# Second layer norm's statistics for the first twelve tiles moved into the end of the first FFN's expert loop; add-back issued earlier in each turn

A Trainium2 kernel in raw Bass, reviewed for correctness before it was run.

## The reference

~~~python
import numpy as np
import jax
import jax.numpy as jnp
def _softmax(x, axis=-1):
    return jax.nn.softmax(x, axis=axis)
def _gelu(x):
    return jax.nn.gelu(x, approximate=True)
def _silu(x):
    return jax.nn.silu(x)
def _sigmoid(x):
    return jax.nn.sigmoid(x)
def _layernorm(x, axis=-1, eps=1e-05):
    m = jnp.mean(x, axis=axis, keepdims=True)
    v = jnp.var(x, axis=axis, keepdims=True)
    return (x - m) / jnp.sqrt(v + eps)
def _scatter_add(tgt, idx, src, axis=0):
    return tgt.at[idx].add(src)
def _segment_sum(src, seg, n):
    return jax.ops.segment_sum(src, seg, n)
kernel_name = 'mk_macaron_d1_jaxref_r8_dc1da6'
def setup_inputs(seed: int=0):
    np.random.seed(seed)
    _w = jnp.asarray
    def _L0_attn_setup():
        import jax, jax.numpy as jnp
        import numpy as np
        HEAD_DIM = 64
        N_HEADS = 16
        BASE = 10000.0
        SCALES = (1.0, 4.0, 16.0)
        def _avg_cos_sin(T, head_dim, base, scales):
            pos = jnp.arange(T, dtype=jnp.float32)
            i = jnp.arange(head_dim // 2, dtype=jnp.float32)
            coss, sins = ([], [])
            for s in scales:
                freqs = 1.0 / (base * s) ** (2.0 * i / head_dim)
                ang = pos[:, None] * freqs[None, :]
                coss.append(jnp.cos(ang))
                sins.append(jnp.sin(ang))
            return (jnp.mean(jnp.stack(coss), 0), jnp.mean(jnp.stack(sins), 0))
        def _rope(x, cos, sin):
            xe = x[..., 0::2]
            xo = x[..., 1::2]
            re = xe * cos - xo * sin
            ro = xe * sin + xo * cos
            return jnp.stack([re, ro], axis=-1).reshape(x.shape)
        key = jax.random.key(seed)
        ks = jax.random.split(key, 5)
        B, T, D = (2, 256, 128)
        s = 1.0 / np.sqrt(D)
        return {'x': jax.random.normal(ks[0], (B, T, D), dtype=jnp.float32), 'Wq': jax.random.normal(ks[1], (D, N_HEADS * HEAD_DIM), dtype=jnp.float32) * s, 'Wk': jax.random.normal(ks[2], (D, N_HEADS * HEAD_DIM), dtype=jnp.float32) * s, 'Wv': jax.random.normal(ks[3], (D, N_HEADS * HEAD_DIM), dtype=jnp.float32) * s, 'Wo': jax.random.normal(ks[4], (N_HEADS * HEAD_DIM, D), dtype=jnp.float32) * s}
    _L0_attn_in = _L0_attn_setup()
    def _L0_ffn_setup():
        import jax, jax.numpy as jnp
        import numpy as np
        H, E, DFF = (128, 8, 512)
        key = jax.random.key(seed)
        ks = jax.random.split(key, 7)
        s = lambda *shape: 1.0 / np.sqrt(shape[-2] if len(shape) > 1 else shape[-1])
        x = jax.random.normal(ks[0], (2, 256, H), dtype=jnp.float32)
        Wr = jax.random.normal(ks[1], (H, E), dtype=jnp.float32) * (1.0 / np.sqrt(H))
        br = jnp.zeros((E,), dtype=jnp.float32)
        W1 = jax.random.normal(ks[2], (E, H, DFF), dtype=jnp.float32) * (1.0 / np.sqrt(H))
        b1 = jnp.zeros((E, DFF), dtype=jnp.float32)
        W2 = jax.random.normal(ks[3], (E, DFF, H), dtype=jnp.float32) * (1.0 / np.sqrt(DFF))
        b2 = jnp.zeros((E, H), dtype=jnp.float32)
        return {'x': x, 'Wr': Wr, 'br': br, 'W1': W1, 'b1': b1, 'W2': W2, 'b2': b2}
    _L0_ffn_in = _L0_ffn_setup()
    _d = {'L0_attn_x': _L0_attn_in['x'], 'L0_attn_Wq': _L0_attn_in['Wq'], 'L0_attn_Wk': _L0_attn_in['Wk'], 'L0_attn_Wv': _L0_attn_in['Wv'], 'L0_attn_Wo': _L0_attn_in['Wo'], 'L0_ffn_Wr': _L0_ffn_in['Wr'], 'L0_ffn_br': _L0_ffn_in['br'], 'L0_ffn_W1': _L0_ffn_in['W1'], 'L0_ffn_b1': _L0_ffn_in['b1'], 'L0_ffn_W2': _L0_ffn_in['W2'], 'L0_ffn_b2': _L0_ffn_in['b2']}
    _x0 = _d['L0_attn_x']
    _d['L0_attn_x'] = jax.random.normal(jax.random.fold_in(jax.random.key(seed), 1), (16, 256, 128), dtype=_x0.dtype)
    del _x0
    return _d
def reference(L0_attn_x, L0_attn_Wq, L0_attn_Wk, L0_attn_Wv, L0_attn_Wo, L0_ffn_Wr, L0_ffn_br, L0_ffn_W1, L0_ffn_b1, L0_ffn_W2, L0_ffn_b2):
    def _L0_attn_ref(x, Wq, Wk, Wv, Wo):
        import jax, jax.numpy as jnp
        import numpy as np
        HEAD_DIM = 64
        N_HEADS = 16
        BASE = 10000.0
        SCALES = (1.0, 4.0, 16.0)
        def _avg_cos_sin(T, head_dim, base, scales):
            pos = jnp.arange(T, dtype=jnp.float32)
            i = jnp.arange(head_dim // 2, dtype=jnp.float32)
            coss, sins = ([], [])
            for s in scales:
                freqs = 1.0 / (base * s) ** (2.0 * i / head_dim)
                ang = pos[:, None] * freqs[None, :]
                coss.append(jnp.cos(ang))
                sins.append(jnp.sin(ang))
            return (jnp.mean(jnp.stack(coss), 0), jnp.mean(jnp.stack(sins), 0))
        def _rope(x, cos, sin):
            xe = x[..., 0::2]
            xo = x[..., 1::2]
            re = xe * cos - xo * sin
            ro = xe * sin + xo * cos
            return jnp.stack([re, ro], axis=-1).reshape(x.shape)
        B, T, D = x.shape
        H, hd = (N_HEADS, HEAD_DIM)
        q = (x @ Wq).reshape(B, T, H, hd).transpose(0, 2, 1, 3)
        k = (x @ Wk).reshape(B, T, H, hd).transpose(0, 2, 1, 3)
        v = (x @ Wv).reshape(B, T, H, hd).transpose(0, 2, 1, 3)
        cos, sin = _avg_cos_sin(T, hd, BASE, SCALES)
        q = _rope(q, cos, sin)
        k = _rope(k, cos, sin)
        scale = 1.0 / np.sqrt(hd).astype(np.float32)
        attn = jax.nn.softmax(jnp.einsum('bhqd,bhkd->bhqk', q, k) * scale, axis=-1)
        out = jnp.einsum('bhqk,bhkd->bhqd', attn, v)
        out = out.transpose(0, 2, 1, 3).reshape(B, T, H * hd)
        return out @ Wo
    def _L0_ffn_ref(x, Wr, br, W1, b1, W2, b2):
        import jax, jax.numpy as jnp
        import numpy as np
        H, E, DFF = (128, 8, 512)
        B, S, Hd = x.shape
        n_exp = W1.shape[0]
        xt = x.reshape(-1, Hd)
        logits = xt @ Wr + br
        probs = jax.nn.softmax(logits, axis=-1)
        gate = jnp.max(probs, axis=-1)
        idx = jnp.argmax(probs, axis=-1)
        h1 = jnp.maximum(jnp.einsum('th,ehf->etf', xt, W1) + b1[:, None, :], 0.0)
        ye = jnp.einsum('etf,efh->eth', h1, W2) + b2[:, None, :]
        onehot = jax.nn.one_hot(idx, n_exp, dtype=xt.dtype)
        y = jnp.einsum('te,eth->th', onehot, ye) * gate[:, None]
        return y.reshape(B, S, Hd)
    x = L0_attn_x
    x = x + 0.5 * _L0_ffn_ref(_layernorm(x, axis=-1), L0_ffn_Wr, L0_ffn_br, L0_ffn_W1, L0_ffn_b1, L0_ffn_W2, L0_ffn_b2)
    x = x + _L0_attn_ref(_layernorm(x, axis=-1), L0_attn_Wq, L0_attn_Wk, L0_attn_Wv, L0_attn_Wo)
    x = x + 0.5 * _L0_ffn_ref(_layernorm(x, axis=-1), L0_ffn_Wr, L0_ffn_br, L0_ffn_W1, L0_ffn_b1, L0_ffn_W2, L0_ffn_b2)
    return x
_drawn_inputs = setup_inputs
def setup_inputs(seed=0):
    import zlib
    import numpy as np
    out = dict(_drawn_inputs(seed))
    spreads = {'L0_ffn_br': (0.0, 0.1), 'L0_ffn_b1': (0.0, 0.271), 'L0_ffn_b2': (0.0, 0.1)}
    factors = {}
    for name, (base, spread) in spreads.items():
        noise = np.random.default_rng([zlib.crc32(name.encode()), seed]).standard_normal(out[name].shape)
        drawn = base * np.exp(spread * noise) if base else spread * noise
        out[name] = jnp.asarray(drawn.astype(out[name].dtype))
    for name, factor in factors.items():
        out[name] = (out[name] * factor).astype(out[name].dtype)
    return out
~~~

## The kernel before

This version passed the check below.

Parts that the change does not touch are left out, as marked.

~~~python
from contextlib import ExitStack
import concourse.bass as bass
from concourse import mybir
F32 = mybir.dt.float32
F32R = mybir.dt.float32r
I32 = mybir.dt.int32
U32 = mybir.dt.uint32
ALU = mybir.AluOpType
ACT = mybir.ActivationFunctionType
AX = mybir.AxisListType
P = 128
BATCH, SEQ, D = 16, 256, 128
HEADS, HEAD = 16, 64
EXPERTS, DFF = 8, 512
TILES = BATCH * SEQ // P
QT = SEQ // P
PARTS = 2
PT = TILES // PARTS
NGP = PT + EXPERTS
NG = PARTS * NGP
FC = DFF // P
HALF = HEADS // 2
PAIRS = HALF // 2
EPS = 1e-5
ROW = 4
RING = 4
C_ID, C_LOW, C_ONE = 0, P, 2 * P
C_ROPE = 3 * P
C_DESC = C_ROPE + 4 * QT * HEAD
C_THR = C_DESC + EXPERTS
C_TIX = C_THR + PT
C_ALL = C_TIX + NGP
def constants():
    import numpy as np
    f = np.float32
    c = np.zeros((P, C_ALL), f)
# ... lines 37 to 59 left out
def macaron_kernel(nc, x, wq, wk, wv, wo, wr, br, w1, b1, w2, b2, consts, out):
    x_t = x.rearrange("b (n p) d -> p (b n) d", p=P)
    out_t = out.rearrange("b (n p) d -> p (b n) d", p=P)
    grouped_x = [nc.dram_tensor(f"grouped_x{k}", [NGP * P, D], F32).ap() for k in range(PARTS)]
    grouped_y = [nc.dram_tensor(f"grouped_y{k}", [NGP * P, D], F32).ap() for k in range(PARTS)]
    with ExitStack() as ctx:
        def sb(name, shape, dt=F32):
            return ctx.enter_context(nc.sbuf_tensor(name, shape, dt))
        def sem(name):
            return ctx.enter_context(nc.semaphore(name))
        bank = [ctx.enter_context(nc.psum_tensor(f"bank{n}", [P, 512], F32)) for n in range(8)]
        con = sb("con", [P, C_ALL])
        X = sb("X", [P, TILES, D])
        XN = sb("XN", [P, TILES, D])
# ... lines 74 to 85 left out
        Wo = sb("Wo", [P, HEADS // 2, D])
        stats = sb("stats", [P, TILES, 6])
        mv = sb("mv", [P, TILES, 2])
        ln = sb("ln", [P, 6, TILES])
        rstd = ln[:, 5, :]
        XNT = sb("XNT", [P, 2, ROW * P])
        R = sb("R", [P, 8, TILES * EXPERTS])
        small = sb("small", [P, 12, TILES])
        first_le = sb("first_le", [P, PARTS, NGP, EXPERTS - 1])
        expert_f = sb("expert_f", [P, NG])
        expert_of = sb("expert_of", [P, NG], I32)
        place = sb("place", [P, TILES], U32)
        half_gate = sb("half_gate", [P, TILES])
        XG = sb("XG", [P, RING, D])
        XT_hi = sb("XT_hi", [P, 2, P], F32R)
# ... lines 101 to 103 left out
        HT = shared[:, 2 * DFF:4 * DFF].rearrange("p (r c t) -> p r c t", r=2, c=FC)
        Y = sb("Y", [P, RING, D])
# ... lines 106 to 114 left out
        V = sb("V", [P, 2, QT, 512])
# ... lines 116 to 118 left out
        E = sb("E", [P, 4, QT, SEQ])
        W1_raw = (E[:, :, :, :].rearrange("p r t s -> p (r t s)"), V[:, :, :, :].rearrange("p h t s -> p (h t s)"))
        W1_HALF = EXPERTS * DFF // 2
        ET = sb("ET", [P, 2, QT * SEQ])
        OT = shared[:, :].rearrange("p (j s) -> p j s", j=HEADS // 2)
# ... lines 124 to 152 left out
        def ffn_sems(n):
# ... lines 154 to 177 left out
            s.y_stored = [sem(f"f{n}_y_stored{r}") for r in range(RING)]
            s.gathered = [sem(f"f{n}_gathered{r}") for r in range(TILES // ROW)]
            s.added = sem(f"f{n}_added")
            s.measured = sem(f"f{n}_measured")
            return s
        ffn = [ffn_sems(0), ffn_sems(1)]
        ln2_var = sem("ln2_var")
        ln2_sqrt = sem("ln2_sqrt")
        xn_set = sem("xn_set")
        xT_mm = sem("xT_mm")
# ... lines 188 to 210 left out
        LOGIT_BANK, X_BANK = 6, (0, 7)
        def ffn_load_store(sp, s):
# ... lines 213 to 220 left out
            for part in range(PARTS):
# ... lines 222 to 226 left out
                else:
                    with sp.Fori(first, first + behind // RING) as q:
                        for r in range(RING):
                            load(part, q * RING + r, r, q * RING + (r - RING + 1))
                            store(part - 1, q * RING + (r - behind), r)
                with sp.Fori(first + behind // RING, first + NGP // RING) as q:
                    for r in range(RING):
                        load(part, q * RING + r, r, q * RING + (r - RING + 1))
                        store(part, q * RING + (r - behind), r)
            for j in range(NG - behind, NG):
                store(PARTS - 1, j, j % RING)
        def ffn_tensor(pe, s, n):
# ... lines 239 to 259 left out
            def expert(r):
                return pe.snap(experts[r % RING], min_val=0, max_val=EXPERTS - 1)
            def slot(q, r, w1=True, th=True, tx=True, w2=True, ahead=True):
                j, p = q * RING + r, r % 2
                if w1:
# ... lines 265 to 301 left out
            for j in range(RING):
                slot(0, j, th=j >= 1, w2=j >= 2)
            with pe.Fori(1, NG // RING - 1) as q:
                for r in range(RING):
                    slot(q, r)
            for r in range(RING):
                slot(NG // RING - 1, r, tx=r < 2, ahead=r < RING - 1)
            slot(NG // RING, 0, w1=False, tx=False)
            slot(NG // RING, 1, w1=False, th=False, tx=False)
        def turn_rows(pe, s, g):
            pe.wait_ge(s.normed, ROW * (g + 1))
# ... lines 313 to 317 left out
        def rank(pe, s, part):
            pe.wait_ge(s.onehot, part + 1)
            cols = slice(part * PT * EXPERTS, (part + 1) * PT * EXPERTS)
            pe.matmul(bank[3][:, cols], lower, R[:, 3, cols], start=True, stop=True)
            pe.matmul(bank[4][:, cols], ones_sq, R[:, 3, cols], start=True, stop=True).then_inc(s.ranked, 1)
        def logits(pe, s, g):
            pe.wait_ge(s.turned_out, g + 1)
            for k in range(ROW):
                t = g * ROW + k
                mm = pe.matmul(bank[LOGIT_BANK][:, t * EXPERTS:(t + 1) * EXPERTS], XNT[:, g % 2, k * P:(k + 1) * P],
                               Wr[:, :], start=True, stop=True)
            mm.then_inc(s.logits, 1)
        def of_part(part):
            return slice(part * PT, (part + 1) * PT)
        def act_sqrt(act, sl, var_ready, count, sqrt_ready):
            act.wait_ge(var_ready, count)
            act.activation(ln[:, 1, sl], ln[:, 0, sl], ACT.Sqrt).then_inc(sqrt_ready, 1)
        def turned_out(act, s, g):
            act.wait_ge(s.turned, g + 1)
            if g >= 2:
                act.wait_ge(s.logits, g - 1)
            act.activation(XNT[:, g % 2, :], bank[g % 2][:, :], ACT.Copy).then_inc(s.turned_out, 1)
        def ffn_scalar(act, s, n):
            for part in range(PARTS):
                if part == 1 or n == 0:
                    act_sqrt(act, of_part(part), s.var_ready, part + 1, s.sqrt_ready)
                    for g in range(part * PT // ROW, (part + 1) * PT // ROW):
                        turned_out(act, s, g)
                if part == 0 and n == 0:
                    act.wait_ge(w1_in, 16 * 2)
                    for k in range(2):
                        act.activation(W1_hi[:, k * W1_HALF:(k + 1) * W1_HALF], W1_raw[k], ACT.Copy
                                       ).then_inc(w1_hi_set, 1)
                cols = slice(part * PT * EXPERTS, (part + 1) * PT * EXPERTS)
                act.wait_ge(s.shifted, part + 1)
                act.activation(R[:, 4, cols], R[:, 1, cols], ACT.Exp).then_inc(s.exped, 1)
            def copy_x(j, p):
                act.wait_ge(s.xt_mm, j + 1)
                if not (isinstance(j, int) and j < 2):
                    act.wait_ge(s.h_mm, j - 1)
                act.activation(XT_hi[:, p, :], bank[X_BANK[p]][:, 0:P], ACT.Copy).then_inc(s.xt_hi_out, 1)
            def slot(j, p, xt=True):
                act.wait_ge(s.h_mm, j + 1)
                if not (isinstance(j, int) and j < 2):
                    act.wait_ge(s.ht_mm, j - 1)
                act.activation(Hs[:, p, :], bank[1 + p][:, :], ACT.Copy).then_inc(s.h_out, 1)
                if xt:
                    copy_x(j + 2, p)
            copy_x(0, 0)
            copy_x(1, 1)
            slot(0, 0)
            slot(1, 1)
            with act.Fori(1, NG // 2 - 1) as q:
                for p in range(2):
                    slot(q * 2 + p, p)
            slot(NG - 2, 0, xt=False)
            slot(NG - 1, 1, xt=False)
        def norm_stats(dve, sl, s_var, s_sqrt, count):
            link(dve, dve.tensor_scalar(ln[:, 0, sl], mv[:, sl, 1], EPS, None, ALU.add))
            dve.drain().then_inc(s_var, 1)
            dve.wait_ge(s_sqrt, count)
            link(dve, dve.reciprocal(ln[:, 2, sl], ln[:, 1, sl]))
            link(dve, dve.tensor_tensor(ln[:, 3, sl], ln[:, 0, sl], ln[:, 2, sl], ALU.mult))
            link(dve, dve.tensor_tensor(ln[:, 4, sl], ln[:, 1, sl], ln[:, 3, sl], ALU.add))
            link(dve, dve.tensor_scalar(ln[:, 3, sl], ln[:, 4, sl], 0.5, None, ALU.mult))
            link(dve, dve.reciprocal(rstd[:, sl], ln[:, 3, sl]))
        def row_stats(dve, part):
            for t in range(part * PT, (part + 1) * PT):
                if t % 8 == 0:
                    dve.wait_ge(x_in[t // 8], 16)
                ins = dve.bn_stats(stats[:, t, :], X[:, t, :])
            link(dve, ins)
        def aggregate(dve, tiles):
            for t in tiles:
                ins = dve.bn_aggr(mv[:, t, :], stats[:, t, :])
            link(dve, ins)
        def normalise(dve, s, tiles):
            for t in tiles:
                dve.tensor_scalar(XN[:, t, :], X[:, t, :], mv[:, t, 0:1], rstd[:, t:t + 1],
                                  ALU.subtract, ALU.mult).then_inc(s.normed, 1)
        def split_w1(dve, n):
            dve.wait_ge(w1_in, 16 * 2 * (n + 1))
            dve.wait_ge(w1_hi_set, 2)
            for k in range(2):
                cols = slice(k * W1_HALF, (k + 1) * W1_HALF)
                dve.tensor_tensor(W1_lo[:, cols], W1_raw[k], W1_hi[:, cols].bitcast(F32), ALU.subtract
                                  ).then_inc(w1_lo_set, 1)
        def ffn_vector(dve, s, n):
            if n == 0:
                for part in range(PARTS):
                    row_stats(dve, part)
                    if part == 1:
                        route(dve, s, n, 0)
                    aggregate(dve, range(part * PT, (part + 1) * PT))
                    norm_stats(dve, of_part(part), s.var_ready, s.sqrt_ready, part + 1)
                    normalise(dve, s, range(part * PT, (part + 1) * PT))
                split_w1(dve, n)
                route(dve, s, n, 1)
            else:
                dve.wait_ge(wo_added, BATCH)
                for t in range(TILES - QT, TILES):
                    ins = dve.bn_stats(stats[:, t, :], X[:, t, :])
                link(dve, ins)
                aggregate(dve, range(TILES - QT, TILES))
                norm_stats(dve, of_part(1), s.var_ready, s.sqrt_ready, 2)
                normalise(dve, s, range(PT, TILES))
                split_w1(dve, n)
                route(dve, s, n, 1)
            multiply(dve, s, n)
        def route(dve, s, n, part):
# ... lines 428 to 440 left out
            desc = con[:, C_DESC:C_DESC + EXPERTS].unsqueeze(1).to_broadcast(full)
            sl = of_part(part)
            cols = slice(part * PT * EXPERTS, (part + 1) * PT * EXPERTS)
            lg, sh, cand, oh, ex, cnt, inc, exc = (R[:, k, cols] for k in range(8))
            mx, cm, se = (small[:, k, sl] for k in range(3))
# ... lines 446 to 474 left out
            dve.tensor_copy(place[:, sl], place_f).then_inc(s.placed, 1)
            tiles = slice(part * NGP, (part + 1) * NGP)
            le = [P, NGP, EXPERTS - 1]
            link(dve, dve.tensor_tensor(first_le[:, part, :, :], upto[:, 0:EXPERTS - 1].unsqueeze(1).to_broadcast(le),
# ... lines 479 to 484 left out
            link(dve, dve.tensor_scalar(half_gate[:, sl], gate, 0.5, None, ALU.mult))
        def add_back(dve, s, t):
            row = slice(t, t + 1) if isinstance(t, int) else bass.ds(t, 1)
            dve.scalar_tensor_tensor(out=X[:, row, :].squeeze(1), in0=XN[:, row, :].squeeze(1),
                                     scalar=half_gate[:, row], in1=X[:, row, :].squeeze(1),
                                     op0=ALU.mult, op1=ALU.add).then_inc(s.added, 1)
        def multiply(dve, s, n):
            dve.wait_ge(s.routed, PARTS)
            experts = [dve.alloc_register(f"dve_f{n}_expert{r}") for r in range(RING)]
            def load_expert(q, r):
                dve.reg_load(experts[r % RING], expert_of[0:1, bass.ds(q * RING + r, 1)])
            def expert(r):
                return dve.snap(experts[r % RING], min_val=0, max_val=EXPERTS - 1)
            def relu(q, r, ahead=True):
                j, p = q * RING + r, r % 2
                e = expert(r)
                dve.wait_ge(s.ht_mm, j + 1)
                if not (isinstance(j, int) and j < 2):
                    dve.wait_ge(s.y_mm, j - 1)
                for c in range(FC):
                    ins = dve.tensor_scalar(HT[:, p, c, :], bank[3 + p][:, c * P:(c + 1) * P],
                                            b1_col[:, bass.ds(e * FC + c, 1)], 0.0, ALU.add, ALU.max)
                ins.then_inc(s.ht_out, 1)
                if ahead:
                    load_expert(q, r + 1)
            def x_lo(j, r):
                dve.wait_ge(s.xt_hi_out, j + 1)
                if not (isinstance(j, int) and j < 2):
                    dve.wait_ge(s.h_mm, j - 1)
                dve.tensor_tensor(XT_lo[:, r % 2, :], bank[X_BANK[r % 2]][:, 0:P], XT_hi[:, r % 2, :].bitcast(F32),
                                  ALU.subtract).then_inc(s.xt_lo_out, 1)
            def add_b2(j, r, stores):
                e = expert(r)
                dve.wait_ge(s.y_mm, j + 1)
                if stores is not None:
                    dve.wait_ge(s.y_stored[r], stores * 16)
                dve.tensor_tensor(Y[:, r, :], bank[5 + r % 2][:, 0:D], b2_all[:, bass.ds(e * D, D)],
                                  ALU.add).then_inc(s.y_out, 1)
            load_expert(0, 0)
            for j in range(3):
                x_lo(j, j)
            for j in range(RING):
                relu(0, j)
                x_lo(j + 3, j + 3)
                if j >= 1:
                    add_b2(j - 1, j - 1, None)
            last = NG // RING - 1
            back = NG // RING - PT // RING
            def turn(q, groups, end=False):
                for r in range(RING):
                    relu(q, r, ahead=not (end and r == RING - 1))
                    if not end or r + 3 < RING:
                        x_lo(q * RING + (r + 3), r + 3)
                    add_b2(q * RING + (r - 1), (r - 1) % RING, q if r else q - 1)
                    if groups:
                        t = (q - back) * RING + r
                        add_back(dve, s, t)
                        if n == 0:
                            dve.wait_ge(s.added, t + 1)
                            dve.bn_stats(stats[:, bass.ds(t, 1), :].squeeze(1),
                                         X[:, bass.ds(t, 1), :].squeeze(1)).then_inc(s.measured, 1)
            for first, end, groups in ((1, back, ()), (back, back + PT // RING // 2, (0, 1)),
                                       (back + PT // RING // 2, last, (2, 3))):
                for g in groups:
                    dve.wait_ge(s.gathered[g], 16 * ROW)
                with dve.Fori(first, end) as q:
                    turn(q, groups)
            turn(last, True, end=True)
            add_b2(NG - 1, RING - 1, NG // RING - 1)
        def ffn_gpsimd(pool, s, n):
            for part in range(PARTS):
                pool.wait_ge(s.placed, part + 1)
                if n == 0 and part == 0:
                    pool.wait_ge(zero_fill, 16 * PARTS)
                for t in range(part * PT, (part + 1) * PT):
                    pool.indirect_dma_start(out=grouped_x[part], out_offset=bass.IndirectOffsetOnAxis(ap=place[:, t:t + 1], axis=0),
                                            in_=XN[:, t, :], in_offset=None).then_inc(s.scattered[part], 16)
            if n == 0:
                pool.wait_ge(attn_w_in, 16 * 7)
                pool.tensor_copy(w_hi[:, :, :], w_raw[:, :, :]).then_inc(w_hi_set, 1)
                pool.wait_ge(w_hi_set, 1)
                pool.tensor_tensor(w_lo[:, :, :], w_raw[:, :, :], w_hi[:, :, :].bitcast(F32),
                                   ALU.subtract).then_inc(w_lo_set, 1)
            results_stored(pool, s, 0)
            for t in range(PT):
                gather(pool, s, t)
            if n == 1:
                results_stored(pool, s, 1)
                for t in range(PT, TILES):
                    gather(pool, s, t)
        def results_stored(pool, s, part):
            for r in range(RING):
                pool.wait_ge(s.y_stored[r], 16 * (part + 1) * (NGP // RING))
            pool.wait_ge(s.scattered[part], 16 * PT)
        def gather(pool, s, t):
            pool.indirect_dma_start(out=XN[:, t, :], out_offset=None, in_=grouped_y[t // PT],
                                    in_offset=bass.IndirectOffsetOnAxis(ap=place[:, t:t + 1], axis=0)
                                    ).then_inc(s.gathered[t // ROW], 16)
        WO_BANK, LAST_WO_BANK, TX_BANK = 6, 7, 0
        ACT_PROBS = (0, 8, 10)
        REST_AT = 1 + PT // 4
        V_AT = ((4, 5), (6, 7))
        PROB_LAG, TURN_LAG, PV_LAG = 2, 3, 4
        def behind(b, h, lag):
            return (b - 1, h - lag + HEADS) if h < lag else (b, h - lag)
        def pe_turn_x(pe, b, first=False):
            pe.wait_ge(xn_set, b + 1)
            if not first:
                pe.wait_ge(v_set, 4 * b - 1)
            for t in range(QT):
                mm = pe.transpose(bank[TX_BANK][:, t * P:(t + 1) * P], xn[:, t, :], ident)
            mm.then_inc(xT_mm, 1)
        def pe_project(pe, tau, half, m):
            kind, t = m // QT, m % QT
            bk = m % 2
# ... lines 600 to 704 left out
        def attention_tensor(pe):
# ... lines 706 to 711 left out
            pe_batch(pe, 0, first=True)
            with pe.Fori(1, BATCH - 1) as b:
                pe_batch(pe, b)
            pe_batch(pe, BATCH - 1, last=True)
# ... lines 716 to 738 left out
        def act_et(act, b, h, first=False):
            act.wait_ge(et_mm, HEADS * b + h + 1)
            if not first:
                act.wait_ge(pv_mm, HEADS * b + h - 1)
            act.activation(ET[:, h % 2, :], bank[4 + h % 2][:, :], ACT.Copy).then_inc(et_set, 1)
        def act_exp(act, b, h, first=False):
            act.wait_ge(max_set, HEADS * b + h + 1)
            if not first:
                act.wait_ge(et_mm, HEADS * b + h - 3)
            for t in range(QT):
                ins = act.activation(E[:, h % 4, t, :], bank[2 + h % 2][:, t * SEQ:(t + 1) * SEQ], ACT.Exp,
                                     bias=negmax[:, h % 2, t:t + 1], accum_out=total[:, h % 2, t:t + 1])
            ins.then_inc(exp_set, 1)
        def act_prob(act, b, h):
            act.wait_ge(recip_set, HEADS * b + h + 1)
            for t in range(QT):
                ins = act.activation(E[:, h % 4, t, :], E[:, h % 4, t, :], ACT.Copy, scale=recip[:, h % 2, t:t + 1])
            ins.then_inc(prob_act_set, 1)
        def act_batch(act, b, first=False, last=False):
            for half in range(2):
                prep = not (last and half == 1)
                tau = 2 * b + half + 1
                tgt = 1 - half
                for i in range(HALF):
                    h = HALF * half + i
                    if last and half == 1 and i > HALF - PT // ROW:
                        turned_out(act, ffn[1], i - (HALF - PT // ROW) - 1)
                    if i == 0 or i == 3:
                        act_hi(act, 2 * b + half, half, 2 if i == 0 else 3)
                    if prep and i >= 6:
                        act_hi(act, tau, tgt, i - 6)
                    if h % 2 == 0 and not (first and h < PV_LAG + 2):
                        eb, eh = behind(b, h, PV_LAG + 2)
                        act_ot(act, eb, eh // 2, first=first)
                    if not (first and h < 1):
                        act_exp(act, *behind(b, h, 1), first=first and h < 5)
                    if not (first and h < TURN_LAG):
                        act_et(act, *behind(b, h, TURN_LAG), first=first and h - TURN_LAG < 2)
                    if (h - PROB_LAG) % HEADS in ACT_PROBS and not (first and h < PROB_LAG):
                        act_prob(act, *behind(b, h, PROB_LAG))
                    if prep and i in V_AT[half]:
                        act_v(act, tau, tgt, V_AT[half].index(i))
                    if half == 0 and i == 6 and not last:
                        act_x_hi(act, b + 1)
                    if last and half == 1 and i == 1:
                        act_sqrt(act, of_part(0), ffn[1].var_ready, 1, ffn[1].sqrt_ready)
        def attention_scalar(act):
            act_sqrt(act, of_part(0), ln2_var, 1, ln2_sqrt)
            act_x_hi(act, 0)
            for t in range(QT):
                act_v(act, 0, 0, t)
            for j in range(PAIRS - 2):
                act_hi(act, 0, 0, j)
            act_batch(act, 0, first=True)
            with act.Fori(1, REST_AT) as b:
                act_batch(act, b)
            act_sqrt(act, of_part(1), ln2_var, 2, ln2_sqrt)
            act.activation(ln[:, 4, 0:1], ones[:, 0:1], ACT.Exp)
            with act.Fori(REST_AT, BATCH - 1) as b:
                act_batch(act, b)
            act_batch(act, BATCH - 1, last=True)
            for h in range(HEADS, HEADS + PV_LAG + 1):
                if h == HEADS:
                    turned_out(act, ffn[1], PT // ROW - 1)
                    act_exp(act, BATCH - 1, HEADS - 1)
                if h % 2 == 0:
                    act_ot(act, BATCH - 1, (h - PV_LAG - 2) // 2)
                if h - TURN_LAG < HEADS:
                    act_et(act, BATCH - 1, h - TURN_LAG)
        def dve_xn(dve, b, first=False):
            if not first:
                dve.wait_ge(xT_mm, b)
            for t in range(QT):
                tile = b * QT + t
                ins = dve.tensor_scalar(xn[:, t, :], X[:, bass.ds(tile, 1), :].squeeze(1) if not isinstance(b, int) else X[:, tile, :],
                                        mv[:, bass.ds(tile, 1), 0:1].squeeze(1), rstd[:, bass.ds(tile, 1)],
                                        ALU.subtract, ALU.mult)
            ins.then_inc(xn_set, 1)
        def dve_x_lo(dve, b):
            dve.wait_ge(xT_hi_set, b + 1)
            dve.tensor_tensor(xT_lo[:, :], bank[TX_BANK][:, 0:SEQ], xT_hi[:, :].bitcast(F32),
                              ALU.subtract).then_inc(xT_lo_set, 1)
        def dve_rope(dve, n, half, m, first=False):
            kind, t = m // QT, m % QT
            dve.wait_ge(proj_mm, 6 * n + m + 1)
            if not (first and m < 2):
                dve.wait_ge(rot_set, 4 * n + m - 1)
            src = bank[m % 2][:, :]
            pb = m % 2
            dve.tensor_tensor(rot_u[:, pb, :].rearrange("p (h d) -> p h d", d=HEAD),
                              src.rearrange("p (h d) -> p h d", d=HEAD),
                              table(kind, 0, t).unsqueeze(1).to_broadcast([P, HALF, HEAD]), ALU.mult)
            dve.tensor_tensor(rot_w[:, pb, :].rearrange("p (h j d) -> p h j d", j=2, h=HALF)[:, :, ::-1, :],
                              src.rearrange("p (h j d) -> p h j d", j=2, h=HALF),
                              table(kind, 1, t).rearrange("p (j d) -> p j d", j=2).unsqueeze(1)
                              .to_broadcast([P, HALF, 2, HEAD // 2]), ALU.mult).then_inc(rope_w, 1)
        def dve_lo(dve, n, half, j):
            dve.wait_ge(qk_hi_set, 4 * n + j + 1)
            dve.tensor_tensor(qk_lo[:, half, j, :, :], bank[6][:, :].rearrange("p (k s) -> p k s", k=2),
                              qk_hi[:, half, j, :, :].bitcast(F32), ALU.subtract).then_inc(qk_lo_set, 1)
        def dve_max(dve, b, h):
            dve.wait_ge(score_mm, HEADS * b + h + 1)
            dve.tensor_reduce(negmax[:, h % 2, :], bank[2 + h % 2][:, :].rearrange("p (t s) -> p t s", t=QT),
                              AX.X, ALU.max, negate=True).then_inc(max_set, 1)
# ... lines 843 to 855 left out
                              ALU.add).then_inc(wo_added, 1)
        def dve_measure(dve, b):
            dve.wait_ge(wo_added, b + 1)
            for t in range(QT):
                row = bass.ds(b * QT + t, 1)
                dve.bn_stats(stats[:, row, :].squeeze(1), X[:, row, :].squeeze(1)).then_inc(ffn[1].measured, 1)
        def dve_batch(dve, b, first=False, last=False, rest=False):
            for half in range(2):
                prep = not (last and half == 1)
                tau = 2 * b + half + 1
                tgt = 1 - half
                for i in range(HALF):
                    h = HALF * half + i
                    if i == 0 or (i == 4 and half == 0):
                        dve_lo(dve, 2 * b + half, half, 2 if i == 0 else 3)
                    if prep and i >= 6:
                        dve_lo(dve, tau, tgt, i - 6)
                    if not (first and h < PROB_LAG):
                        dve_prob(dve, *behind(b, h, PROB_LAG))
                    if i == 4 and half == 1:
                        dve_lo(dve, 2 * b + half, half, 3)
                    dve_max(dve, b, h)
                    if half == 0 and i == 5 and not first:
                        dve_wo(dve, b - 1)
                    if half == 0 and i == 4 and not last:
                        dve_xn(dve, b + 1)
                    if prep and i < 4:
                        dve_rope(dve, tau, tgt, i)
                    if half == 0 and i == 6 and not last:
                        dve_x_lo(dve, b + 1)
                    if half == 0 and i == 7 and not first:
                        dve_measure(dve, b - 1)
                    if last and half == 1 and i == 1:
                        dve.wait_ge(ffn[1].measured, PT)
                        aggregate(dve, range(PT))
                        norm_stats(dve, of_part(0), ffn[1].var_ready, ffn[1].sqrt_ready, 1)
                    if last and half == 1 and i == 2:
                        dve.wait_ge(turn_mm, 4 * 2 * BATCH)
                    if last and half == 1 and 2 <= i < 2 + PT // ROW:
                        normalise(dve, ffn[1], range((i - 2) * ROW, (i - 1) * ROW))
                    if half == 1 and i >= 4 and rest:
                        t = PT + (b - 1) * 4 + (i - 4)
                        add_back(dve, ffn[0], t)
                        dve.wait_ge(ffn[0].added, t + 1)
                        dve.bn_stats(stats[:, bass.ds(t, 1), :].squeeze(1),
                                     X[:, bass.ds(t, 1), :].squeeze(1)).then_inc(ffn[0].measured, 1)
        def attention_vector(dve):
            dve.wait_ge(ffn[0].measured, PT)
            aggregate(dve, range(PT))
            norm_stats(dve, of_part(0), ln2_var, ln2_sqrt, 1)
            dve_xn(dve, 0, first=True)
            dve_x_lo(dve, 0)
            for m in range(4):
                dve_rope(dve, 0, 0, m, first=True)
            for j in range(PAIRS - 2):
                dve_lo(dve, 0, 0, j)
            dve_batch(dve, 0, first=True)
            for g in range(PT // ROW, TILES // ROW):
                dve.wait_ge(ffn[0].gathered[g], 16 * ROW)
            with dve.Fori(1, REST_AT) as b:
                dve_batch(dve, b, rest=True)
            dve.wait_ge(ffn[0].measured, TILES)
            aggregate(dve, range(PT, TILES))
            norm_stats(dve, of_part(1), ln2_var, ln2_sqrt, 2)
            with dve.Fori(REST_AT, BATCH - 1) as b:
                dve_batch(dve, b)
            dve_batch(dve, BATCH - 1, last=True)
            for h in range(HEADS - PROB_LAG, HEADS):
                dve_prob(dve, BATCH - 1, h)
            dve.wait_ge(ffn[1].measured, TILES - QT)
            route(dve, ffn[1], 1, 0)
            aggregate(dve, range(PT, TILES - QT))
            dve_wo(dve, BATCH - 1, last=True)
            dve.wait_ge(wo_added, BATCH)
        def pool_rot(pool, n, m):
            pool.wait_ge(rope_w, 4 * n + m + 1)
            if m == 0 and not (isinstance(n, int) and n == 0):
                pool.wait_ge(turn_mm, 4 * n)
            pool.tensor_tensor(rot[:, m // QT, m % QT, :], rot_u[:, m % 2, :], rot_w[:, m % 2, :],
                               ALU.add).then_inc(rot_set, 1)
        def attention_gpsimd(pool):
            pool.wait_ge(ffn[0].added, PT)
            for m in range(4):
                pool_rot(pool, 0, m)
            results_stored(pool, ffn[0], 1)
            for n in range(1, 3):
                for m in range(4):
                    pool_rot(pool, n, m)
                for t in range(PT + (n - 1) * PT // 2, PT + n * PT // 2):
                    gather(pool, ffn[0], t)
            with pool.Fori(3, 2 * BATCH) as n:
                for m in range(4):
                    pool_rot(pool, n, m)
        def load_w1(sp):
            for k in range(2):
                sp.dma_start(W1_raw[k].rearrange("p (e f) -> p e f", e=EXPERTS // 2),
                             w1[k * EXPERTS // 2:(k + 1) * EXPERTS // 2].rearrange("e p f -> p e f")).then_inc(w1_in, 16)
        @block.sync
        def _(sp):
            sp.dma_start(con[:, :], consts).then_inc(con_in, 16)
            for g in range(4):
                sp.dma_start(X[:, 8 * g:8 * g + 8, :], x_t[:, 8 * g:8 * g + 8, :]).then_inc(x_in[g], 16)
            sp.dma_start(Wr[:, :], wr).then_inc(small_in, 16)
            sp.dma_start(br_all[:, :], br.rearrange("(a e) -> a e", a=1).to_broadcast([P, EXPERTS])).then_inc(small_in, 16)
            sp.dma_start(b1_rows[:, :], b1.rearrange("e (c p) -> (e c) p", p=P)).then_inc(small_in, 16)
            sp.dma_start(b2_all[:, :], b2.rearrange("(a e) d -> a (e d)", a=1).to_broadcast([P, EXPERTS * D])
                         ).then_inc(small_in, 16)
            sp.wait_ge(const_set, 1)
            for k in range(PARTS):
                sp.dma_start(grouped_x[k].rearrange("(n p) d -> p n d", p=P),
                             zero[:, :].unsqueeze(1).to_broadcast([P, NGP, D])).then_inc(zero_fill, 16)
# ... lines 967 to 976 left out
            ffn_load_store(sp, ffn[1])
            for g in range(TILES // ROW):
                sp.wait_ge(ffn[1].added, ROW * (g + 1))
                sp.dma_start(out_t[:, ROW * g:ROW * g + ROW, :], X[:, ROW * g:ROW * g + ROW, :]).then_inc(out_done, 16)
            sp.wait_ge(out_done, 16 * (TILES // ROW))
        @block.tensor
        def _(pe):
# ... lines 984 to 993 left out
        def _(dve):
# ... lines 995 to 998 left out
            ffn_vector(dve, ffn[1], 1)
            for t in range(PT, TILES):
                if t % ROW == 0:
                    dve.wait_ge(ffn[1].gathered[t // ROW], 16 * ROW)
                add_back(dve, ffn[1], t)
        @block.gpsimd
        def _(pool):
# ... lines 1006 to 1010 left out
def kernel(L0_attn_x, L0_attn_Wq, L0_attn_Wk, L0_attn_Wv, L0_attn_Wo, L0_ffn_Wr, L0_ffn_br, L0_ffn_W1, L0_ffn_b1,
           L0_ffn_W2, L0_ffn_b2):
    import numpy as np
    import concourse.bacc as bacc
    from concourse.bass_utils import run_bass_kernel_spmd
    arrays = {
# ... lines 1017 to 1023 left out
    args = [nc.dram_tensor(name, a.shape, mybir.dt.from_np(a.dtype), kind="ExternalInput").ap()
            for name, a in arrays.items()]
    out = nc.dram_tensor("out_0", (BATCH, SEQ, D), F32, kind="ExternalOutput").ap()
# ... lines 1027 to 1030 left out
~~~

## The change

The second layer norm's statistics for the first tiles are finished inside the first FFN's expert loop, so attention can begin normalising at once. Twelve tiles (`PT - RING`) are aggregated before the last turn, while the expert pipeline still has four groups to go. ScalarE takes the matching square root between its loop and its last slots. The other twenty tiles join the later statistics at `REST_AT`, and `add_back` is issued ahead of `add_b2` so that its completion is covered before `bn_stats` needs it.

~~~diff
--- before.py
+++ after.py
@@ -366,11 +366,15 @@
             copy_x(0, 0)
             copy_x(1, 1)
             slot(0, 0)
             slot(1, 1)
-            with act.Fori(1, NG // 2 - 1) as q:
+            with act.Fori(1, NG // 2 - 2) as q:
                 for p in range(2):
                     slot(q * 2 + p, p)
+            if n == 0:
+                act_sqrt(act, slice(0, PT - RING), ln2_var, 1, ln2_sqrt)
+            slot(NG - 4, 0)
+            slot(NG - 3, 1)
             slot(NG - 2, 0, xt=False)
             slot(NG - 1, 1, xt=False)
         def norm_stats(dve, sl, s_var, s_sqrt, count):
             link(dve, dve.tensor_scalar(ln[:, 0, sl], mv[:, sl, 1], EPS, None, ALU.add))
@@ -534,12 +538,13 @@
                 for r in range(RING):
                     relu(q, r, ahead=not (end and r == RING - 1))
                     if not end or r + 3 < RING:
                         x_lo(q * RING + (r + 3), r + 3)
+                    t = (q - back) * RING + r
+                    if groups:
+                        add_back(dve, s, t)
                     add_b2(q * RING + (r - 1), (r - 1) % RING, q if r else q - 1)
                     if groups:
-                        t = (q - back) * RING + r
-                        add_back(dve, s, t)
                         if n == 0:
                             dve.wait_ge(s.added, t + 1)
                             dve.bn_stats(stats[:, bass.ds(t, 1), :].squeeze(1),
                                          X[:, bass.ds(t, 1), :].squeeze(1)).then_inc(s.measured, 1)
@@ -548,8 +553,12 @@
                 for g in groups:
                     dve.wait_ge(s.gathered[g], 16 * ROW)
                 with dve.Fori(first, end) as q:
                     turn(q, groups)
+            if n == 0:
+                dve.wait_ge(s.measured, PT - RING)
+                aggregate(dve, range(PT - RING))
+                norm_stats(dve, slice(0, PT - RING), ln2_var, ln2_sqrt, 1)
             turn(last, True, end=True)
             add_b2(NG - 1, RING - 1, NG // RING - 1)
         def ffn_gpsimd(pool, s, n):
             for part in range(PARTS):
@@ -782,18 +791,17 @@
                         act_x_hi(act, b + 1)
                     if last and half == 1 and i == 1:
                         act_sqrt(act, of_part(0), ffn[1].var_ready, 1, ffn[1].sqrt_ready)
         def attention_scalar(act):
-            act_sqrt(act, of_part(0), ln2_var, 1, ln2_sqrt)
             act_x_hi(act, 0)
             for t in range(QT):
                 act_v(act, 0, 0, t)
             for j in range(PAIRS - 2):
                 act_hi(act, 0, 0, j)
             act_batch(act, 0, first=True)
             with act.Fori(1, REST_AT) as b:
                 act_batch(act, b)
-            act_sqrt(act, of_part(1), ln2_var, 2, ln2_sqrt)
+            act_sqrt(act, slice(PT - RING, TILES), ln2_var, 2, ln2_sqrt)
             act.activation(ln[:, 4, 0:1], ones[:, 0:1], ACT.Exp)
             with act.Fori(REST_AT, BATCH - 1) as b:
                 act_batch(act, b)
             act_batch(act, BATCH - 1, last=True)
@@ -899,11 +907,8 @@
                         dve.wait_ge(ffn[0].added, t + 1)
                         dve.bn_stats(stats[:, bass.ds(t, 1), :].squeeze(1),
                                      X[:, bass.ds(t, 1), :].squeeze(1)).then_inc(ffn[0].measured, 1)
         def attention_vector(dve):
-            dve.wait_ge(ffn[0].measured, PT)
-            aggregate(dve, range(PT))
-            norm_stats(dve, of_part(0), ln2_var, ln2_sqrt, 1)
             dve_xn(dve, 0, first=True)
             dve_x_lo(dve, 0)
             for m in range(4):
                 dve_rope(dve, 0, 0, m, first=True)
@@ -914,10 +919,10 @@
                 dve.wait_ge(ffn[0].gathered[g], 16 * ROW)
             with dve.Fori(1, REST_AT) as b:
                 dve_batch(dve, b, rest=True)
             dve.wait_ge(ffn[0].measured, TILES)
-            aggregate(dve, range(PT, TILES))
-            norm_stats(dve, of_part(1), ln2_var, ln2_sqrt, 2)
+            aggregate(dve, range(PT - RING, TILES))
+            norm_stats(dve, slice(PT - RING, TILES), ln2_var, ln2_sqrt, 2)
             with dve.Fori(REST_AT, BATCH - 1) as b:
                 dve_batch(dve, b)
             dve_batch(dve, BATCH - 1, last=True)
             for h in range(HEADS - PROB_LAG, HEADS):
~~~

## The check

The check is the build for the chip, then a run in the instruction-level simulator with its race detector on. The run must end, and the outputs must be finite and agree with the reference within bounds. The ways it can end:

A. it passes
B. a data race: two accesses to the same memory (SBUF, PSUM or DRAM) that nothing orders, a PSUM bank conflict among them
C. a semaphore race: a wait that different increments can meet, or an increment or clear that is not ordered with a wait and can change what the wait sees
D. deadlock or hang: instructions wait on each other for ever, whether the build finds the cycle, the simulator stops, or the run times out
E. NaN or inf turns up in an output or on the way
F. wrong values: finite, but they differ from the reference by more than the check allows
G. a read of memory that was never written or still holds another tile's data, or an access out of bounds
H. the build refuses the kernel: no space, an operand or instruction that the hardware rules do not allow, or a check of the builder such as low-precision accumulation
I. the chip stops the program with an error

## The review, before the run

Sizes: TILES=32, PT=16, NGP=24, NG=48, RING=4, `back`=8, `last`=11.

**Which tiles attention needs early.** Batch b normalises batch b+1, and the `rest=True` loop runs b=1..4. The last `dve_xn` before the second statistics is therefore batch 5, which reads tiles 10 and 11. Twelve tiles are exactly enough. The later calls cover 12..31 in `aggregate`, `norm_stats` and the sqrt alike. Safe.

**Measured counts.** Turns 8, 9 and 10 produce t=0..11, so `wait_ge(s.measured, PT - RING)` asks for 12 and 12 arrive. The last turn adds 13..16, and attention's rest loop brings the count to TILES before the second aggregate. Safe.

**add_back moved earlier.** It reads `XN`, `half_gate` and `X`. Groups 0..3 are awaited in `gathered` before the loops that use them. `add_b2` touches only `Y`, a PSUM bank and `b2_all`, so the swap creates no hazard. `wait_ge(s.added, t + 1)` still precedes `bn_stats`. Computing `t` in the loop with no groups only builds an unused expression.

**ln and mv reuse.** The first layer norm's readers of `mv` and `rstd` are earlier on VectorE, and VectorE has since passed the `link` waits on its own later steps in `route`, which cover them. The two slices, 0:12 and 12:32, do not overlap. `ln2_var` and `ln2_sqrt` still reach 1 and then 2 in order. Safe.

**ScalarE slot coverage.** `Fori(1, 22)` runs slots 2..43. The explicit slots 44 and 45 follow, then 46 and 47 with `xt=False`. Every slot runs once, and `copy_x` covers 0..47. The counts are right; the position of the new handshake is what needs tracing.

**The handshake, which deserves the least trust.** ScalarE executes `act_sqrt(act, slice(0, PT - RING), ln2_var, 1, ln2_sqrt)` after slot 43. That begins with `act.wait_ge(var_ready, count)`, which holds all later ScalarE work. Slot j issues `copy_x(j + 2, p)`, so the copies done by then are 0..45 and `xt_hi_out` stands at 46. `copy_x(46)` belongs to `slot(NG - 4, 0)`, after the sqrt.

VectorE raises `ln2_var` to 1 only inside the new `norm_stats`, after the loop with q=10 has ended. In that trip `x_lo(q * RING + (r + 3), r + 3)` runs for j=43, 44, 45 and 46. `x_lo` starts with `dve.wait_ge(s.xt_hi_out, j + 1)`, so r=3 requires 47.

- VectorE at q=10, r=3 waits for `xt_hi_out` >= 47. Only `copy_x(46)` in ScalarE's slot 44 can supply it.
- ScalarE, before slot 44, waits for `ln2_var` >= 1. Only the `drain` in `norm_stats`, after VectorE's q=10 trip, can supply it.

Both engines run in order, and none of the code shown raises either semaphore elsewhere ahead of these waits. The relus do not cause this: `relu` for j=43 needs `ht_mm` >= 44, which slot 43's `Hs` copy allows. The cause is `x_lo`, which runs three groups ahead of the relu while ScalarE's copy runs only two ahead of its slot.

The old code had no such cycle, because its sqrt came after all 48 slots and VectorE's wait came after all turns. Putting the new sqrt after `slot(NG - 4, 0)` would break the cycle: `copy_x(46)` would then be issued, and slot 44 needs only h and ht matmuls that VectorE's earlier steps in this trip already allow.

**Before the stall.** No new unordered access appears up to that point, and the arithmetic is unchanged, so a race or a wrong value has no place to surface first.

Chances: A 3%, B 2%, C 1%, D 91%, E 0.5%, F 1%, G 0.5%, H 1%, I 0%.

Forecast: D

## The result

The version deadlocked.

~~~text
DeadlockException: Deadlock detected!
simulate(): machine quiescent with 6 timeline(s) still parked — deadlock:
  core 0 I-1350: parked on SemWait { wait: SyncWait { sync_type: semaphore, id: 141, ant_name: Some("f0_h_out"), wait_mode: sem_ge_imm, wait_value: Some(45), wait_reg: None }, receive_overhead_ns: 12 }
  core 0 I-3787: parked on SemWait { wait: SyncWait { sync_type: semaphore, id: 201, ant_name: Some("ln2_var"), wait_mode: sem_ge_imm, wait_value: Some(1), wait_reg: None }, receive_overhead_ns: 8 }
  core 0 I-3789: parked on DeviceAcquire { device: Engine { engine: Activation, component: WAIT_STAGE }, role: OTHER, parts: DeviceParts { mask: 65535, mode: 0 } }
  core 0 I-388: parked on SemWait { wait: SyncWait { sync_type: semaphore, id: 145, ant_name: Some("f0_y_out"), wait_mode: sem_ge_imm, wait_value: Some(43), wait_reg: None }, receive_overhead_ns: 0 }
  core 0 I-5970: parked on SemWait { wait: SyncWait { sync_type: semaphore, id: 138, ant_name: Some("f0_xt_hi_out"), wait_mode: sem_ge_imm, wait_value: Some(47), wait_reg: None }, receive_overhead_ns: 11 }
  core 0 I-8840: parked on SemWait { wait: SyncWait { sync_type: semaphore, id: 158, ant_name: Some("f0_added"), wait_mode: sem_ge_imm, wait_value: Some(16), wait_reg: None }, receive_overhead_ns: 8 }
  Core 0: DVE waits for ACT, ACT waits for DVE.
  The program has branches, so an instruction said to be still to come may never run.
  Core 0: DVE is stuck at I-5970 (EventSemaphore, just before kernel.py:518): f0_xt_hi_out (Sem138) is 46 and must be >= 47. ACT I-3793 (Activation, kernel.py:358) would add 1, but comes 4 instructions after I-3787, where ACT is stuck; 1 more instruction would add to it.
  Core 0: ACT is stuck at I-3787 (Activation, kernel.py:334): ln2_var (Sem201) is 0 and must be >= 1. DVE I-6004 (Drain, just before kernel.py:383) would add 1, but comes 23 instructions after I-5970, where DVE is stuck; 1 more instruction would add to it.
  Core 0: PL is stuck at I-8840 (EventSemaphore, just before kernel.py:939): f0_added (Sem158) is 11 and must be >= 16. DVE I-5822 (TensorScalarPtr, kernel.py:492) adds 1 on each pass of its loop, and DVE is stuck in that loop at I-5970; 11 more instructions would add to it.
  Core 0: PE is stuck at I-1350 (EventSemaphore, just before kernel.py:280): f0_h_out (Sem141) is 44 and must be >= 45. ACT I-3790 (Activation, kernel.py:363) would add 1, but comes 2 instructions after I-3787, where ACT is stuck; 3 more instructions would add to it.
[cut]
~~~

## The repair

A later version passed the same check. Against the failing version:

~~~diff
--- before.py
+++ after.py
@@ -364,21 +364,21 @@
                 if xt:
                     copy_x(j + 2, p)
             copy_x(0, 0)
             copy_x(1, 1)
             slot(0, 0)
             slot(1, 1)
             with act.Fori(1, NG // 2 - 2) as q:
                 for p in range(2):
                     slot(q * 2 + p, p)
+            slot(NG - 4, 0)
             if n == 0:
                 act_sqrt(act, slice(0, PT - RING), ln2_var, 1, ln2_sqrt)
-            slot(NG - 4, 0)
             slot(NG - 3, 1)
             slot(NG - 2, 0, xt=False)
             slot(NG - 1, 1, xt=False)
         def norm_stats(dve, sl, s_var, s_sqrt, count):
             link(dve, dve.tensor_scalar(ln[:, 0, sl], mv[:, sl, 1], EPS, None, ALU.add))
             dve.drain().then_inc(s_var, 1)
             dve.wait_ge(s_sqrt, count)
             link(dve, dve.reciprocal(ln[:, 2, sl], ln[:, 1, sl]))
             link(dve, dve.tensor_tensor(ln[:, 3, sl], ln[:, 0, sl], ln[:, 2, sl], ALU.mult))
~~~

## Why

The fault is where ScalarE's new wait stands relative to a copy that VectorE needs first.

**Code order on ScalarE.** `with act.Fori(1, NG // 2 - 2) as q:` is `Fori(1, 22)`, so the loop ends after slot 43. Slot j ends with `copy_x(j + 2, p)`, so the copies issued by then are 0 to 45 and `xt_hi_out` stands at 46. Next comes `act_sqrt(act, slice(0, PT - RING), ln2_var, 1, ln2_sqrt)`, which begins with `act.wait_ge(var_ready, count)`. Only after it comes `slot(NG - 4, 0)`, which is slot 44 and holds `copy_x(46)`.

**Code order on VectorE.** The loops with groups run q = 8, 9 and then q = 10. In the trip q = 10, r = 3, `x_lo(q * RING + (r + 3), r + 3)` is `x_lo(46)`, and `dve.wait_ge(s.xt_hi_out, j + 1)` asks for 47. The new `norm_stats`, whose `dve.drain().then_inc(s_var, 1)` raises `ln2_var`, stands after that loop.

So VectorE waits for a copy that ScalarE issues after its square-root wait. ScalarE waits for a drain that VectorE reaches after its wait for that copy. The report says exactly this: `f0_xt_hi_out (Sem138) is 46 and must be >= 47`, with the supplying ACT instruction 4 after the stuck one, and `ln2_var (Sem201) is 0 and must be >= 1`, with the supplying drain 23 after the stuck one.

The other waiters follow from the same trip.
- `f0_added` is 11 because in r = 3 `add_back` for t = 11 follows the stuck `x_lo`. GpSimd waits for 16.
- `f0_h_out` is 44 because slot 44's `Hs` copy is behind the stuck wait. TensorE waits for 45.
- The wait for `f0_y_out` at 43 needs `add_b2(42)`, which also follows the stuck `x_lo` in r = 3.

The older version had no cycle. There ScalarE's square root came after all 48 slots, in `attention_scalar`, and VectorE's `aggregate` and `norm_stats` came after every turn.

**The repair.** Its only effect is to move `slot(NG - 4, 0)` in front of `act_sqrt`. `copy_x(46)` now precedes the wait, `xt_hi_out` reaches 47, and VectorE can leave the loop and raise `ln2_var`. One of slot 44's own waits can be closed from the lines shown: `ht_mm` >= 43 holds, because VectorE had already passed `relu` for 43, which needs `ht_mm` >= 44. The next copy, 47, stays behind the square root. It is needed by `x_lo(47)` in the last turn, which follows `norm_stats` on VectorE, so no cycle returns there.

This removes the cycle itself; no wait was dropped and no count changed. The rest of the original change is untouched in the repair: the earlier `add_back`, the 12/20 split of tiles and the later slices passed the check as they were.

The evidence does not show the TensorE lines that raise `h_mm` and `xt_mm`, so that slot 44 gets those counts rests on the passing run. Whether the square root could stand later still, for instance after `slot(NG - 3, 1)`, is not run.

## On a chip

The program would hang on a chip too, since the two waits depend on each other and no timing can satisfy either; this rests on the order of the code, and it was not run on a chip. The Trainium skill's page "Debugging Trainium Hangs" lists an unsatisfiable set of semaphore waits as a cause of kernel hangs, and says the execute then ends in `NRT_TIMEOUT` or status 1204.

## The review in hindsight

The review was right, and the deciding step was numerical. It counted copies 0 to 45 before the new wait, giving `xt_hi_out` 46, and set that against the 47 that `x_lo` needs at q = 10, r = 3. It then placed the drain that raises `ln2_var` after that same trip. The tool printed the same two semaphores and values.

Its reason also held: `x_lo` runs three groups ahead of the relu, while ScalarE's copy runs two ahead of its slot. The cure it proposed, the square root after `slot(NG - 4, 0)`, is the repair that passed.

One sentence was looser than the code. "slot 44 needs only h and ht matmuls" leaves out that `copy_x(46)` inside the slot also waits on `act.wait_ge(s.xt_mm, j + 1)`, here 47. The TensorE lines that raise that count are left out, so only the passing run closes it; the verdict did not depend on it.

## What to carry to other kernels

When a handshake between two engines is moved into the middle of a software pipeline, write down for each engine what it must still supply after the new wait and what the other needs before its signal. Use the real run-ahead of each stage at the trip where the loop is cut. A copy that runs two groups ahead on one engine and its consumer that runs three ahead on the other can make a position one slot too early a deadlock. Matching totals of increments and waits do not show this, since here the code still issues every slot once and the totals still match, although the run stopped before slot 44.
